# A change to a kernel

A Trainium2 kernel in raw Bass. Each change is traced through the code before it is run; then its result is given, and at the end why.

## The inputs

From the reference program:

~~~python
kernel_name = 'mk_decoder_preln_d2_seqx_r8_edf5b8'
~~~

The reference program's inputs, by name, type and shape:

~~~text
x: float32 [64, 64, 128]
ctx_1024: float32 [64, 64, 128]
L0_attn_wq: float32 [128, 128]
L0_attn_bq: float32 [128]
L0_attn_wk: float32 [128, 128]
L0_attn_bk: float32 [128]
L0_attn_wv: float32 [128, 128]
L0_attn_bv: float32 [128]
L0_attn_wo: float32 [128, 128]
L0_attn_bo: float32 [128]
L0_xattn_igate_kernel: float32 [384, 4]
L0_xattn_igate_bias: float32 [4]
L0_xattn_fgate_kernel: float32 [384, 4]
L0_xattn_fgate_bias: float32 [4]
L0_xattn_outnorm_scale: float32 [128]
L0_ffn_sW1: float32 [1, 128, 512]
L0_ffn_sb1: float32 [1, 512]
L0_ffn_sW2: float32 [1, 512, 128]
L0_ffn_sb2: float32 [1, 128]
L0_ffn_rW1: float32 [15, 128, 256]
L0_ffn_rb1: float32 [15, 256]
L0_ffn_rW2: float32 [15, 256, 128]
L0_ffn_rb2: float32 [15, 128]
L0_ffn_gW: float32 [128, 15]
L0_ffn_gb: float32 [15]
L1_attn_Wq: float32 [128, 128]
L1_attn_Wk: float32 [128, 128]
L1_attn_Wv: float32 [128, 128]
L1_attn_Wo: float32 [128, 128]
L1_xattn_gamma_x: float32 [128]
L1_xattn_beta_x: float32 [128]
L1_xattn_gamma_l: float32 [128]
L1_xattn_beta_l: float32 [128]
L1_xattn_Wq: float32 [128, 512]
L1_xattn_Wkv: float32 [128, 1024]
L1_xattn_Wo: float32 [512, 128]
L1_ffn_phi: float32 [128, 64, 32]
L1_ffn_W: float32 [64, 128, 128]
L1_ffn_b: float32 [64, 128]
~~~

## The kernel

This version passes the check below. Parts that the changes do not touch are left out, as marked.

~~~python
from contextlib import ExitStack
import numpy as np
import concourse.bass as bass
from concourse import mybir
from concourse.alu_op_type import AluOpType as ALU
ACT = mybir.ActivationFunctionType
F32 = mybir.dt.float32
BF16 = mybir.dt.bfloat16
F32R = mybir.dt.float32r
AX = mybir.AxisListType.X
P = 128
B, S, D = 64, 64, 128
NT = B * S // P
PER = P // S
LN_EPS = 1e-5
GATES = 64
def has(k, n=NT):
# ... lines 18 to 60 left out
def load_and_norm(nc, g, io):
# ... lines 62 to 64 left out
    with Mem(nc, "ld") as m:
        ctx = m.sb("ctx", [P, R, D])
# ... lines 67 to 69 left out
        xn = m.sb("xn", [P, R, D])
        cn = m.sb("cn", [P, R, D])
# ... lines 72 to 157 left out
class Norm:
    def __init__(self, m, g, levels, x_made, keep=False):
# ... lines 160 to 164 left out
        self.xn = m.sb("n_xn", [P, 2, levels, D])
# ... lines 166 to 222 left out
def attention(nc, g, io, layer):
# ... lines 224 to 226 left out
    with Mem(nc, f"at{layer}") as m:
# ... lines 228 to 232 left out
        if rope:
            table = m.sb("table", [P, 4, S])
            cols = m.sb("cols", [P, 5])
            bo = m.sb("bo", [P, D])
            loads += [(table[:, :, :], io["c_rope8"].rearrange("p (a s) -> p a s", a=4)), (cols[:, :], io["w0_cols"]),
                      (bo[:, :], io["w0_bo"].rearrange("(a d) -> a d", a=1).to_broadcast([P, D]))]
# ... lines 239 to 248 left out
        p_qk, p_v, p_o, p_y = m.ps("p_qk"), m.ps("p_v"), m.ps("p_o"), m.ps("p_y")
        p_s = [m.ps(f"p_s{i}") for i in range(2)]
# ... lines 251 to 254 left out
        s_done, maxed, exped, centred, c_exped = (m.sem(n) for n in ("s_done", "maxed", "exped", "centred", "c_exped"))
        summed, inverted, probs_ready = m.sem("summed"), m.sem("inverted"), m.sem("probs_ready")
# ... lines 257 to 269 left out
        def _(pe):
# ... lines 271 to 273 left out
            def turn(t, u):
# ... lines 275 to 285 left out
                if has(k):
# ... lines 287 to 291 left out
                    pe.matmul(p_y[:, 0:D], oT[:, u % 2, :], w["wo"][:, :], start=True, stop=True).then_inc(y_done, 1)
# ... lines 293 to 327 left out
                if has(k):
                    if has(t - 2):
                        pe.wait_ge(x_made, t - 1)
                    norm.pe_transpose(pe, k, v, p_y[:, P:2 * P])
                k, v = t + 2, (u + 2) % R
                if has(k):
                    pe.wait_ge(q_ready, k + 1)
                    pe.wait_ge(kblk_ready, k + 1)
                    for hf in range(2):
                        if has(k - 1):
                            pe.wait_ge(centred if hf else exped, k)
                        pe.matmul(p_s[hf][:, :], pick[:, :], bias[:, hf * half:(hf + 1) * half], start=True, stop=False)
                        for b in range(PER):
                            mm = pe.matmul(p_s[hf][S * b:S * b + S, :], qT[:, v, b * S:(b + 1) * S],
# ... lines 342 to 345 left out
        def _(dve):
            dve.memset(vblk[:, :, :, :, :], 0.0).then_inc(zeroed, 1)
            dve.wait_ge(consts_in, 16 * len(loads))
            def turn(t, u):
                k, v = t + 1, (u + 1) % R
                if has(k):
                    scores = [p_s[hf][:, :].rearrange("p (h k) -> p h k", h=HH) for hf in range(2)]
# ... lines 353 to 359 left out
                    dve.tensor_tensor(pr[:, v, half:].rearrange("p (h k) -> p h k", h=HH), scores[1],
                                      col_bc(small[:, v, 0, HH:NH], S), ALU.add).then_inc(centred, 1)
                k = t - 2
                if has(k):
# ... lines 364 to 368 left out
                    dve.tensor_tensor(x, p_y[:, 0:D], x, ALU.add).then_inc(x_made, 1)
# ... lines 370 to 373 left out
                if has(k):
                    dve.wait_ge(c_exped, k + 1)
                    dve.tensor_reduce(small[:, v, 1, HH:NH], pr[:, v, half:].rearrange("p (h k) -> p h k", h=HH), AX, ALU.add).then_inc(summed, 1)
# ... lines 377 to 388 left out
                if has(k):
                    dve.wait_ge(summed, k + 1)
# ... lines 391 to 428 left out
        def _(act):
            act.wait_ge(consts_in, 16 * len(loads))
            act.wait_ge(zeroed, 1)
            def turn(t, u):
# ... lines 433 to 441 left out
                if has(k):
# ... lines 443 to 445 left out
                    for h in range(HH):
                        op = act.activation(pr[:, v, h * S:(h + 1) * S], p_s[0][:, h * S:(h + 1) * S], ACT.Exp,
                                            bias=small[:, v, 0, h:h + 1], accum_out=small[:, v, 1, h:h + 1])
                    op.then_inc(exped, 1)
                    act.wait_ge(centred, k + 1)
# ... lines 451 to 482 left out
                if has(t - 2 - levels):
                    norm.act_copy(act, t - 2 - levels, p_y[:, P:2 * P])
            turns(act, turn, first, last, R, head=2, tail=2)
MH, MD = 4, 32
def mlstm(nc, g, io, keep=True):
    R = 4
    W = MH * S
    with Mem(nc, "ml") as m:
# ... lines 491 to 494 left out
        scale = m.sb("scale", [P, D])
        gate_loads = [(wg[:, a, :], io["w_mgates"][a * D:(a + 1) * D, :]) for a in range(3)]
        loads = [(bg[:, :], io["w_mbias"].rearrange("(a d) -> a d", a=1).to_broadcast([P, 2 * MH])),
                 (same[:, :], io["c_same"]), (tri[:, :], io["c_tri"]), (diag[:, :], io["c_diag"]), (causal[:, :], io["c_causal"]),
                 (scale[:, :], io["w_mscale"].rearrange("(a d) -> a d", a=1).to_broadcast([P, D]))]
# ... lines 500 to 513 left out
        cc = m.sb("cc", [P, 2, MH, S])
# ... lines 515 to 710 left out
        def _(act):
# ... lines 712 to 717 left out
            def turn(t, u):
# ... lines 719 to 747 left out
                if has(k):
# ... lines 749 to 752 left out
                    act.activation(hs[:, v].rearrange("p h d -> p (h d)"), p_h[v][:, 0:D], ACT.Copy).then_inc(h_copied, 1)
# ... lines 754 to 762 left out
def experts(nc, g, io):
# ... lines 764 to 768 left out
    with Mem(nc, "ff") as m:
        b1, b2 = m.sb("b1", [P, NC_FF]), m.sb("b2", [NE + 1, D])
# ... lines 771 to 774 left out
        w1h, w2h = m.sb("w1h", [P, NC_FF, P], F32R), m.sb("w2h", [P, NC_FF, D], F32R)
        w1l, w2l = m.sb("w1l", [P, NC_FF, P], F32R), m.sb("w2l", [P, NC_FF, D], F32R)
# ... lines 777 to 808 left out
        p_y, p_t, p_n, p_q = m.ps("p_y"), m.ps("p_t"), m.ps("p_n"), m.ps("p_q")
        consts_in, zeroed = m.sem("consts_in"), m.sem("zeroed")
        w1_done, gelud, scaled, h_used, b_done = (m.sem(n) for n in ("w1_done", "gelud", "scaled", "h_used", "b_done"))
        y_done, y_copied, yt_done, x_made = (m.sem(n) for n in ("y_done", "y_copied", "yt_done", "x_made"))
# ... lines 813 to 849 left out
        def _(pe):
            pe.wait_ge(consts_in, 16 * len(loads))
            pe.wait_ge(zeroed, 3)
            def turn(t, u):
                on, nxt, old = live(t), live(t + 1), live(t - 1)
                def second(t, u, c):
                    wait_split(pe, t, c)
                    q = slot(u, c)
                    pe.matmul(p_y[:, :], w2h[:, c, :], hh[:, q, :], start=c == 0, stop=False)
                    pe.matmul(p_y[:, :], w2h[:, c, :], hl[:, q, :], start=False, stop=False)
                    pe.matmul(p_y[:, :], w2l[:, c, :], hh[:, q, :], start=False, stop=False).then_inc(h_used, 1)
                for c in range(NC_FF):
                    if on:
# ... lines 863 to 882 left out
                        if c == LAG and live(t - 1):
                            pe.wait_ge(y_copied, t)
                        if c >= LAG:
                            second(t, u, c - LAG)
                    if old and c < LAG:
                        second(t - 1, (u - 1) % R, NC_FF - LAG + c)
                        if c == LAG - 1:
                            pe.matmul(p_y[:, :], b2[:, :], gT[:, (u - 1) % R, :], start=False, stop=True).then_inc(y_done, 1)
# ... lines 891 to 909 left out
                    if c == AT_YT and old:
                        pe.wait_ge(y_copied, t)
# ... lines 912 to 1007 left out
        def _(act):
# ... lines 1009 to 1016 left out
            def turn(t, u):
                on, nxt, old = live(t), live(t + 1), live(t - 1)
                for c in range(NC_FF):
# ... lines 1020 to 1027 left out
                    if c == LAG and old:
# ... lines 1029 to 1031 left out
                        act.activation(yT[:, :], p_y[:, :], ACT.Copy).then_inc(y_copied, 1)
# ... lines 1033 to 1064 left out
def cross_attention(nc, g, io):
    R = 4
    K = 2 * S
    with Mem(nc, "xa") as m:
        wq, wk, wks, wv = (m.sb(n, [P, XH * XD]) for n in ("wq", "wk", "wks", "wv"))
        wo = m.sb("wo", [P, XU, D])
# ... lines 1071 to 1084 left out
        p_s = [m.ps(f"p_s{i}") for i in range(2)]
        p_t, p_o, p_y = m.ps("p_t"), m.ps("p_o"), m.ps("p_y")
# ... lines 1087 to 1107 left out
        def _(pe):
# ... lines 1109 to 1111 left out
            def scores(k, v, b):
# ... lines 1113 to 1117 left out
                for i in range(XU):
                    mm = pe.matmul(p_s[b][:, i * K:(i + 1) * K], qblk[:, v, i, b, :, :].rearrange("p h q -> p (h q)"),
# ... lines 1120 to 1129 left out
            def turn(t, u):
# ... lines 1131 to 1178 left out
                if has(t - 1):
                    norm.pe_transpose(pe, t - 1, (u - 1) % 2, p_y[:, P:2 * P])
                if has(t):
# ... lines 1182 to 1185 left out
                    for i in range(XU):
                        mm = pe.matmul(p_y[:, 0:D], oT[:, u % 2, i, :], wo[:, i, :], start=i == 0, stop=i == XU - 1)
# ... lines 1188 to 1190 left out
        def _(dve):
# ... lines 1192 to 1196 left out
            def greatest(k, v, b):
                if has(k):
# ... lines 1199 to 1201 left out
                    dve.tensor_reduce(sm[:, v, b, 0, :], p_s[b][:, :].rearrange("p (i k) -> p i k", i=XU), AX, ALU.max,
# ... lines 1203 to 1209 left out
            def turn(t, u):
# ... lines 1211 to 1232 left out
                if has(t - 1):
# ... lines 1234 to 1236 left out
                    dve.tensor_tensor(x, p_y[:, 0:D], x, ALU.add).then_inc(x_made, 1)
# ... lines 1238 to 1260 left out
        def _(act):
# ... lines 1262 to 1265 left out
            def exps(k, v, b):
                if has(k):
# ... lines 1268 to 1270 left out
                    for i in range(XU):
                        act.activation(pr[:, v, b, i, :], p_s[b][:, i * K:(i + 1) * K], ACT.Exp, bias=sm[:, v, b, 0, i:i + 1],
                                       accum_out=sm[:, v, b, 1, i:i + 1]).then_inc(exped, 1)
            def turn(t, u):
# ... lines 1275 to 1285 left out
                        act.activation(kT[:, v, 2 * i:2 * i + 2, :, 1, :].rearrange("p i b k -> p (i b) k"),
                                       pj[1 + i][:, :].rearrange("p (n c k) -> p n c k", c=2, k=S)[:, :, 1, :], ACT.Copy).then_inc(k_lat, 1)
                    if has(t - 2):
                        act.wait_ge(pv_done, t - 1)
                    for b in range(PER):
                        act.wait_ge(v_done, PER * k + b + 1)
                        act.activation(vv[:, (u + 2) % 4, b, :], pj[1 + b][:, :], ACT.Copy).then_inc(v_ready, 1)
                k, v = t + 1, (u + 1) % 2
                for b in range(PER):
                    if has(t):
                        act.wait_ge(pt_done, PER * t + b + 1)
                        if has(t - 2):
                            act.wait_ge(pv_done, t - 1)
                        act.activation(pT[:, u % 2, b].rearrange("p i k -> p (i k)"), p_t[:, :], ACT.Copy).then_inc(pt_copied, 1)
                exps(t + 1, (u + 1) % 2, 0)
                if has(t):
                    act.wait_ge(pv_done, t + 1)
                    if has(t - 2):
                        act.wait_ge(y_done, t - 1)
                    act.activation(oT[:, u % 2].rearrange("p i q -> p (i q)"), p_o[:, :], ACT.Copy).then_inc(oT_copied, 1)
                if has(t - 1):
                    norm.act_copy(act, t - 1, p_y[:, P:2 * P])
                exps(t + 1, (u + 1) % 2, 1)
            turns(act, turn, first, last, R)
SN, SP = 64, 32
CW = 256
CN = CW // SP
CQ = CW // P
CHUNKS = SN * SP // CW
TU = 2
UNITS = NT // TU
NU = CHUNKS * UNITS
LOWEST = -3e38
PIECES = 8
def phi_chunks(io):
    return io["L1_ffn_phi"].rearrange("d n p -> d (n p)").rearrange("d (c s) -> c d s", c=CHUNKS)
def soft_experts(nc, g, io, out):
    LEAD_LOGITS, LEAD_COMB, LEAD_EXP, LEAD_TURN, LEAD_NORM = 18, 10, 9, 9, 1
    RING_L, RING_C = 36, 20
    E1 = D + 2
    phi_d = phi_chunks(io)
    x_kept = nc.dram_tensor("x_kept", (P, NT, D), F32, kind="Internal").ap()
    w_d = io["w_soft"].rearrange("c d n e -> c d (n e)")
    b_d = io["L1_ffn_b"].rearrange("(c j i) e -> c i j e", c=CHUNKS, i=P // SP)
    out_d = out.rearrange("(t b) s d -> (b s) t d", b=PER)
    xnT = g["xnT"]
    with Mem(nc, "sm") as m:
        combT = m.sb("combT", [P, RING_C, CQ, TU, P])
        logits = m.sb("logits", [P, RING_L, TU, CW])
        acc = m.sb("acc", [P, NT, D + 1])
        xn = m.sb("xn", [P, NT, D])
        phi, w, wb = g["phi"], m.sb("w", [P, 2, CN, D]), m.sb("wb", [P, 2, CQ, D])
        fold = m.sb("fold", [P, P])
        top, peak, other = m.sb("top", [P, TU, CW]), m.sb("peak", [P, 2, CW]), m.sb("other", [S, CW])
        zsum, rz = m.sb("zsum", [P, 2, TU, CW]), m.sb("rz", [P, CW])
        comb = m.sb("comb", [P, 2, TU, CW])
        sT = m.sb("sT", [P, 2, TU, PER, CW])
        yy = m.sb("yy", [P, 2, TU * PER, CQ, E1])
        rmax, nmax, decay = m.sb("rmax", [P, 2, NT]), m.sb("nmax", [P, CHUNKS + 1, NT]), m.sb("decay", [P, CHUNKS, NT])
        total = m.sb("total", [P, NT])
        p_l = [m.ps(f"p_l{i}") for i in range(2)]
        p_s = [m.ps(f"p_s{i}") for i in range(2)]
        p_y = [m.ps(f"p_y{i}") for i in range(2)]
        p_o = [m.ps(f"p_o{i}") for i in range(2)]
        fold_in, x_in, kept, stored = m.sem("fold_in"), m.sem("x_in"), m.sem("kept"), m.sem("stored")
        phi_in, w_in = m.sems("phi_in", 2), m.sems("w_in", 2)
        set_up, xt_done, xt_copied = m.sem("set_up"), m.sem("xt_done"), m.sem("xt_copied")
        l_done, row_maxed, topped, l_copied = (m.sem(n) for n in ("l_done", "row_maxed", "topped", "l_copied"))
        peak_step, nmax_made, decay_made, decayed = (m.sem(n) for n in ("peak_step", "nmax_made", "decay_made", "decayed"))
        combed, turned, turn_copied = m.sem("combed"), m.sem("turned"), m.sem("turn_copied")
        centred, exped, summed, z_done, rz_made, normed = (
            m.sem(n) for n in ("centred", "exped", "summed", "z_done", "rz_made", "normed"))
        s_done, s_copied, y_done, y_copied, o_done, acc_made = (
            m.sem(n) for n in ("s_done", "s_copied", "y_done", "y_copied", "o_done", "acc_made"))
        total_made, averaged, out_made = m.sem("total_made"), m.sem("averaged"), m.sem("out_made")
        used = range(min(USED), max(USED) + 1)
        USED.clear()
        x_back = xnT[:, :].rearrange("p (t d) -> p t d", d=D)
        def pair(i, lead):
            p = i + lead
            return (2 * p, 2 * p + 1) if 0 <= p < NU // 2 else ()
        def parts(j):
            return j // UNITS, j % UNITS
        def fold_of(i):
            p = i + LEAD_NORM
            return p * 2 // UNITS if 0 <= p < NU // 2 and p * 2 % UNITS == 0 else None
        steps = range(-LEAD_LOGITS, NU // 2 + 1)
        with nc.Block() as block:
            @block.sync
            def _(sync):
                sync.sem_clear(used)
        with nc.Block() as block:
            @block.sync
            def _(sync):
                def phi_load(c):
                    sync.wait_ge(l_done, UNITS * (c - 1))
                    sync.dma_start(phi[:, c % 2, :], phi_d[c]).then_inc(phi_in[c % 2], 16)
                def w_load(c):
                    if c >= 2:
                        sync.wait_ge(y_done, 2 * UNITS * (c - 1))
                        sync.wait_ge(y_copied, 2 * UNITS * (c - 1))
                    sync.dma_start(w[:, c % 2, :, :].rearrange("p n e -> p (n e)"), w_d[c]).then_inc(w_in[c % 2], 16)
                    for i in range(P // SP):
                        sync.dma_start(wb[SP * i:SP * (i + 1), c % 2, :, :],
                                       b_d[c:c + 1, i, :, :].to_broadcast([SP, CQ, D])).then_inc(w_in[c % 2], 16)
                sync.dma_start(x_kept[:, :, :], g["xs"][:, :, :]).then_inc(kept, 16)
                sync.dma_start(fold[:, :], io["c_fold"]).then_inc(fold_in, 16)
                w_load(0)
                w_load(1)
                for c in range(2, CHUNKS + 2):
                    if c < CHUNKS:
                        phi_load(c)
                    if 4 <= c:
                        w_load(c - 2)
                sync.wait_ge(l_done, NU)
                sync.wait_ge(xt_done, NT // 4)
                sync.wait_ge(kept, 16)
                sync.dma_start(x_back, x_kept[:, :, :]).then_inc(x_in, 16)
                n = UNITS // PIECES
                for i in range(PIECES):
                    tiles = slice(i * n * TU, (i + 1) * n * TU)
                    sync.wait_ge(out_made, (i + 1) * n * TU)
                    sync.dma_start(out_d[:, tiles, :], acc[:, tiles, 0:D]).then_inc(stored, 16)
                sync.wait_ge(stored, 16 * PIECES)
            @block.tensor
            def _(pe):
                for i in steps:
                    c = fold_of(i)
                    if c is not None:
                        if c == 0:
                            pe.wait_ge(fold_in, 16)
                        pe.wait_ge(summed, UNITS * (c + 1))
                        pe.wait_ge(l_copied, min(2 * (i + LEAD_LOGITS), NU))
                        for a in range(TU):
                            mm = pe.matmul(p_l[1][:, 0:CW], fold[:, :], zsum[:, c % 2, a, :], start=a == 0, stop=a == TU - 1)
                        mm.then_inc(z_done, 1)
                    for j in pair(i, 0):
                        bank = (p_s, p_o)[j % 2]
                        if j == 0:
# ... lines 1425 to 1431 stand in the diff
                        for a in range(TU):
                            for b in range(PER):
                                half = slice(b * S, (b + 1) * S)
                                mm = pe.matmul(bank[b][:, a * CW:(a + 1) * CW], xn[half, (j % UNITS) * TU + a, :],
                                               logits[half, j % RING_L, a, :], start=True, stop=True)
                        mm.then_inc(s_done, 1)
                    for h in range(2):
                        for j in pair(i, LEAD_LOGITS)[h:h + 1]:
                            c, u = parts(j)
                            if u == 0 and c >= 2:
                                pe.wait_ge(phi_in[c % 2], 16 * (c // 2))
                            if j > 1:
                                pe.wait_ge(l_copied, j - 1)
                            if h == 1 and fold_of(i) is not None:
                                pe.wait_ge(rz_made, fold_of(i) + 1)
                            for a in range(TU):
                                t = u * TU + a
                                mm = pe.matmul(p_l[h][:, a * CW:(a + 1) * CW], xnT[:, t * P:(t + 1) * P], phi[:, c % 2, :], start=True, stop=True)
                            mm.then_inc(l_done, 1)
                        for j in pair(i, LEAD_TURN)[h:h + 1]:
                            pe.wait_ge(combed, j + 1)
# ... lines 1453 to 1459 stand in the diff
                                                      comb[:, j % 2, a, q * P:(q + 1) * P], g["ident"][:, :])
                            mm.then_inc(turned, 1)
                    n = i + LEAD_LOGITS
                    if n < NT // 4:
                        bank = (p_s + p_o)[n % 4]
                        if n >= 4:
                            pe.wait_ge(xt_copied, n - 3)
                        for q in range(4):
                            t = 4 * n + q
                            mm = pe.transpose(bank[:, q * P:(q + 1) * P], xnT[:, t * P:(t + 1) * P], g["ident"][:, :])
                        mm.then_inc(xt_done, 1)
                    for j in pair(i, 0):
                        c, u = parts(j)
# ... lines 1473 to 1487 stand in the diff
                        pe.wait_ge(y_copied, 2 * (j + 1))
                        for a in range(TU):
                            for q in range(CQ):
                                for b in range(PER):
                                    mm = pe.matmul(p_o[j % 2][b * S:(b + 1) * S, a * E1:a * E1 + D + 1], combT[:, j % RING_C, q, a, b * S:(b + 1) * S],
                                                   yy[:, j % 2, a * PER + b, q, 0:D + 1], start=q == 0, stop=q == CQ - 1)
                        mm.then_inc(o_done, 1)
            @block.vector
            def _(dve):
                def add_up(j):
                    c, u = parts(j)
                    dve.wait_ge(o_done, j + 1)
                    if u == 0:
                        dve.wait_ge(decayed, c + 1)
                    if c > 0:
                        dve.wait_ge(acc_made, TU * (j - UNITS + 1))
                    for a in range(TU):
                        t = u * TU + a
                        dve.scalar_tensor_tensor(acc[:, t, :], acc[:, t, :], decay[:, c, t:t + 1], p_o[j % 2][:, a * E1:a * E1 + D + 1],
                                                 ALU.mult, ALU.add).then_inc(acc_made, 1)
                    if c == CHUNKS - 1:
                        tiles = slice(u * TU, (u + 1) * TU)
                        dve.wait_ge(acc_made, TU * (j + 1))
                        dve.reciprocal(total[:, tiles], acc[:, tiles, D:D + 1].rearrange("p t a -> p (t a)")).then_inc(total_made, 1)
                        if u == 0:
                            dve.wait_ge(x_in, 16)
                        dve.wait_ge(total_made, u + 1)
                        for a in range(TU):
                            t = u * TU + a
                            dve.scalar_tensor_tensor(acc[:, t, 0:D], acc[:, t, 0:D], total[:, t:t + 1], x_back[:, t, :],
                                                     ALU.mult, ALU.add).then_inc(out_made, 1)
                dve.memset(nmax[:, 0, :], -LOWEST).then_inc(set_up, 1)
                dve.memset(acc[:, :, :], 0.0).then_inc(set_up, 1)
                dve.memset(yy[:, :, :, :, D:D + 1], 1.0).then_inc(set_up, 1)
                dve.wait_ge(set_up, 3)
                for i in steps:
                    for j in pair(i, -1)[1:]:
                        add_up(j)
                    c = fold_of(i)
                    if c is not None:
                        dve.wait_ge(z_done, c + 1)
                        if c > 0:
                            dve.wait_ge(normed, UNITS * c)
                        dve.reciprocal(rz[:, :], p_l[1][:, 0:CW]).then_inc(rz_made, 1)
                    for j in pair(i, LEAD_NORM):
                        dve.wait_ge(rz_made, j // UNITS + 1)
                        dve.wait_ge(summed, j + 1)
                        here = logits[:, j % RING_L, :, :]
                        dve.tensor_tensor(here, here, row_bc(rz[:, :], TU), ALU.mult).then_inc(normed, 1)
                    for j in pair(i, LEAD_LOGITS):
                        c, u = parts(j)
                        both = p_l[j % 2][:, :].rearrange("p (a s) -> p a s", a=TU)
                        dve.wait_ge(l_done, j + 1)
                        if u == 0 and c >= 2:
                            dve.wait_ge(nmax_made, c - 1)
# ... lines 1543 to 1571 stand in the diff
                            if j == 0:
                                dve.wait_ge(kept, 16)
                            dve.tensor_copy(combT[:, j % RING_C, :, :, :].rearrange("p q a t -> p (q a t)"), p_y[j % 2][:, :]).then_inc(turn_copied, 1)
                    for j in pair(i, 0):
                        c, u = parts(j)
                        for a in range(TU):
                            dve.wait_ge(y_done, 2 * j + a + 1)
# ... lines 1579 to 1590 stand in the diff
                        z = zsum[:, c % 2, :, :]
                        pool.wait_ge(exped, j + 1)
                        if u == 0:
                            if c >= 2:
                                pool.wait_ge(z_done, c - 1)
                            pool.tensor_copy(z, logits[:, j % RING_L, :, :]).then_inc(summed, 1)
                        else:
                            pool.wait_ge(summed, j)
                            pool.tensor_tensor(z, z, logits[:, j % RING_L, :, :], ALU.add).then_inc(summed, 1)
# ... lines 1600 to 1605 stand in the diff
                        pool.tensor_tensor(here, here, row_bc(peak[:, c % 2, :], TU), ALU.subtract).then_inc(centred, 1)
            @block.scalar
            def _(act):
                def exp_here(j):
                    act.wait_ge(centred, j + 1)
                    here = logits[:, j % RING_L, :, :].rearrange("p a s -> p (a s)")
                    act.activation(here, here, ACT.Exp).then_inc(exped, 1)
                def turn_copy(j):
                    if j >= UNITS:
                        act.wait_ge(turned, j + 1)
                        if j >= RING_C:
                            act.wait_ge(o_done, j - RING_C + 1)
                        act.activation(combT[:, j % RING_C, :, :, :].rearrange("p q a t -> p (q a t)"), p_y[j % 2][:, :], ACT.Copy).then_inc(turn_copied, 1)
                for i in steps:
                    for j in pair(i, LEAD_EXP)[:1]:
                        exp_here(j)
                    for j in pair(i, 0):
                        act.wait_ge(s_done, j + 1)
                        if j >= 2:
                            act.wait_ge(y_done, 2 * (j - 1))
                        for b in range(PER):
                            act.activation(sT[:, j % 2, :, b, :], (p_s, p_o)[j % 2][b][:, :].rearrange("p (a s) -> p a s", a=TU), ACT.Copy).then_inc(s_copied, 1)
                    for j in pair(i, LEAD_TURN)[:1]:
                        turn_copy(j)
                    for j in pair(i, LEAD_EXP)[1:]:
                        exp_here(j)
                    for j in pair(i, LEAD_TURN)[1:]:
                        turn_copy(j)
                    for j in pair(i, LEAD_COMB):
                        c, u = parts(j)
                        if u == 0:
                            act.wait_ge(nmax_made, c + 1)
                            act.wait_ge(decay_made, c + 1)
                            act.activation(decay[:, c, :], decay[:, c, :], ACT.Exp).then_inc(decayed, 1)
                        act.wait_ge(l_copied, j + 1)
                        if j >= 2:
                            act.wait_ge(turned, j - 1)
                        for a in range(TU):
                            t = u * TU + a
                            op = act.activation(comb[:, j % 2, a, :], logits[:, j % RING_L, a, :], ACT.Exp, bias=nmax[:, c + 1, t:t + 1])
                        op.then_inc(combed, 1)
                    n = i + LEAD_LOGITS
                    if n < NT // 4:
                        act.wait_ge(xt_done, n + 1)
                        act.activation(xn[:, 4 * n:4 * n + 4, :].rearrange("p t d -> p (t d)"), (p_s + p_o)[n % 4][:, :], ACT.Copy).then_inc(xt_copied, 1)
                    for j in pair(i, LEAD_LOGITS):
                        act.wait_ge(topped, j + 1)
                        if j >= RING_L:
                            act.wait_ge(s_done, j - RING_L + 1)
                        act.activation(logits[:, j % RING_L, :, :].rearrange("p a s -> p (a s)"), p_l[j % 2][:, :], ACT.Copy).then_inc(l_copied, 1)
def program(nc, io, out):
    USED.clear()
    with Mem(nc, "g") as m:
        g = {}
        g["ident"] = m.sb("ident", [P, P])
        g["gbx"] = m.sb("gbx", [P, 2])
        g["gbl"] = m.sb("gbl", [P, 2])
        g["neghalf"] = m.sb("neghalf", [P, 4])
        g["eps"] = m.sb("eps", [P, 4])
        g["gate"] = m.sb("gate", [P, GATES])
        g["carries"] = 0
        g["xnT"] = m.sb("xnT", [P, NT * P])
        g["phi"] = m.sb("phi", [P, 2, CW])
        with Mem(nc, "early") as early:
            g["xs"] = early.sb("xs", [P, NT, D])
            g["ctxT"] = early.sb("ctxT", [P, NT * P])
            g["cnT"] = early.sb("cnT", [P, NT * P])
            load_and_norm(nc, g, io)
            attention(nc, g, io, 0)
            mlstm(nc, g, io)
            clear_semaphores(nc)
            experts(nc, g, io)
            attention(nc, g, io, 1)
            clear_semaphores(nc)
            cross_attention(nc, g, io)
        soft_experts(nc, g, io, out)
def shape_constants():
    p = np.arange(P)
    k = np.arange(S)
    later = k[None, :] > (p % S)[:, None]
    c = {"c_ident": np.eye(P)}
    c["c_heads"] = (p // HD)[:, None] == np.arange(NH)[None, :]
    c["c_causal"] = np.where(later, -1e9, 0.0)
    slopes = (2.0 ** (-8.0 * np.arange(1, NH + 1) / NH)).astype(np.float32)
# ... lines 1690 to 1726 left out
def kernel(**inputs):
# ... lines 1728 to 1733 left out
    swap = np.arange(D) ^ 1
# ... lines 1735 to 1753 left out
    arrays["w_soft"] = a["L1_ffn_W"].reshape(CHUNKS, CN, D, D).transpose(0, 2, 1, 3)
# ... lines 1755 to 1758 left out
    out = nc.dram_tensor("out_x", (B, S, D), F32, kind="ExternalOutput").ap()
# ... lines 1760 to 1762 left out
~~~

## The check

Each version is built for the chip and then run in the instruction-level simulator with its race detector on. The run must end, and the outputs must be finite and agree with the reference within bounds. A version can fail by a data race, a semaphore race, a deadlock, NaN or inf, wrong values, a read of memory that it has not written, or a refusal by the build. The simulator fills memory that was never written with NaN and refuses most reads of bytes that still belong to an earlier tile. The race detector takes semaphore waits and drains, with what follows from them, as order. Queue order serves between TensorE's matmuls and transposes, except in the row-tile case below; on another engine it does not order a compute instruction's write after an earlier compute instruction's read, whatever the distance. It also counts as data races, when nothing orders them, two engines on one PSUM bank and 32-partition quadrant, reads included; two matmuls from different row tiles of one tiling mode into one bank and quadrant; and two Pool instructions in which different Q7 cores both read or both write the same 16 partitions, the cores being counted from each operand's start partition. A wait on an engine's compute instruction covers its earlier compute instructions. Most reads of SBUF or PSUM bytes last written under another tensor's name are refused, padding included.

## Change 1, to the kernel above

~~~diff
--- before.py
+++ after.py
@@ -1425,7 +1425,7 @@
                             pe.wait_ge(xt_copied, NT // 4)
                         if j % 2 == 0:
                             if j > 0:
-                                pe.wait_ge(s_copied, 2 * (j - 1))
+                                pe.wait_ge(y_copied, 2 * j)
                         elif j > 1:
                             pe.wait_ge(acc_made, TU * (j - 1))
                         pe.wait_ge(normed, j + 1)
@@ -1453,7 +1453,7 @@
                             if j > 1:
                                 pe.wait_ge(turn_copied, j - 1)
                             if i > 0:
-                                pe.wait_ge(y_copied, 4 * min(i, NU // 2))
+                                pe.wait_ge(y_copied, 4 * (i - 1) + 2)
                             for q in range(CQ):
                                 for a in range(TU):
                                     mm = pe.transpose(p_y[h][:, (q * TU + a) * P:(q * TU + a + 1) * P],
@@ -1473,15 +1473,14 @@
                         if u == 0:
                             pe.wait_ge(w_in[c % 2], 16 * (1 + P // SP) * (c // 2 + 1))
                         pe.wait_ge(s_copied, 2 * (j + 1))
-                        pe.wait_ge(turn_copied, min(2 * (i + LEAD_TURN) + 2, NU))
                         for a in range(TU):
-                            if j > 0:
-                                pe.wait_ge(y_copied, 2 * (j - 1) + a + 1)
+                            if j % 2 == 0:
+                                pe.wait_ge(turn_copied, min(2 * (i + LEAD_TURN) + a + 1, NU))
                             for b in range(PER):
                                 for q in range(CQ):
                                     for k in range(P // SP):
                                         n_ = (P // SP) * q + k
-                                        mm = pe.matmul(p_y[a][SP * k:SP * (k + 1), (b * CQ + q) * D:(b * CQ + q + 1) * D],
+                                        mm = pe.matmul((p_y, p_s)[j % 2][a][SP * k:SP * (k + 1), (b * CQ + q) * D:(b * CQ + q + 1) * D],
                                                        sT[:, j % 2, a, b, n_ * SP:(n_ + 1) * SP], w[:, c % 2, n_, :], start=True, stop=True)
                             mm.then_inc(y_done, 1)
                     for j in pair(i, 0):
@@ -1543,29 +1542,18 @@
                         dve.tensor_reduce(rmax[:, c % 2, u * TU:(u + 1) * TU], both, AX, ALU.max, negate=True).then_inc(row_maxed, 1)
                         if u == 0:
                             if c > 0:
-                                dve.wait_ge(peak_step, 4 * c)
+                                dve.wait_ge(peak_step, 4 * (c - 1) + 1)
                             dve.tensor_copy(top[:, :, :], both).then_inc(topped, 1)
                         else:
                             dve.wait_ge(topped, j)
                             dve.tensor_tensor(top[:, :, :], both, top[:, :, :], ALU.max).then_inc(topped, 1)
                         if u == UNITS - 1:
-                            pk = peak[:, c % 2, :]
                             dve.wait_ge(row_maxed, j + 1)
                             if c > 0:
                                 dve.wait_ge(nmax_made, c)
                             dve.tensor_tensor(nmax[:, c + 1, :], nmax[:, c, :], rmax[:, c % 2, :], ALU.min).then_inc(nmax_made, 1)
-                            dve.wait_ge(topped, j + 1)
-                            if c >= 2:
-                                dve.wait_ge(centred, UNITS * (c - 1))
-                            dve.tensor_tensor(pk, top[:, 0, :], top[:, 1, :], ALU.max).then_inc(peak_step, 1)
                             dve.wait_ge(nmax_made, c + 1)
                             dve.tensor_tensor(decay[:, c, :], nmax[:, c + 1, :], nmax[:, c, :], ALU.subtract).then_inc(decay_made, 1)
-                            dve.wait_ge(peak_step, 4 * c + 1)
-                            dve.tensor_copy(other[:, :], pk[S:P, :]).then_inc(peak_step, 1)
-                            dve.wait_ge(peak_step, 4 * c + 2)
-                            dve.tensor_tensor(pk[0:S, :], pk[0:S, :], other[:, :], ALU.max).then_inc(peak_step, 1)
-                            dve.wait_ge(peak_step, 4 * c + 3)
-                            dve.tensor_copy(pk[S:P, :], pk[0:S, :]).then_inc(peak_step, 1)
                     for j in pair(i, LEAD_TURN):
                         if j < UNITS:
                             dve.wait_ge(turned, j + 1)
@@ -1579,12 +1567,24 @@
                             if j >= 2:
                                 dve.wait_ge(o_done, j - 1)
                             dve.tensor_tensor(yy[:, j % 2, a * PER:(a + 1) * PER, :, 0:D],
-                                              p_y[a][:, :].rearrange("p (b q e) -> p b q e", b=PER, q=CQ),
+                                              (p_y, p_s)[j % 2][a][:, :].rearrange("p (b q e) -> p b q e", b=PER, q=CQ),
                                               wb[:, c % 2, :, :].unsqueeze(1).to_broadcast([P, PER, CQ, D]), ALU.add).then_inc(y_copied, 1)
                     for j in pair(i, 0)[:1]:
                         add_up(j)
             @block.gpsimd
             def _(pool):
+                def fold_peak(c):
+                    pk = peak[:, c % 2, :]
+                    pool.wait_ge(topped, UNITS * (c + 1))
+                    if c >= 2:
+                        pool.wait_ge(centred, UNITS * (c - 1))
+                    pool.tensor_tensor(pk, top[:, 0, :], top[:, 1, :], ALU.max).then_inc(peak_step, 1)
+                    pool.wait_ge(peak_step, 4 * c + 1)
+                    pool.tensor_copy(other[:, :], pk[S:P, :]).then_inc(peak_step, 1)
+                    pool.wait_ge(peak_step, 4 * c + 2)
+                    pool.tensor_tensor(pk[0:S, :], pk[0:S, :], other[:, :], ALU.max).then_inc(peak_step, 1)
+                    pool.wait_ge(peak_step, 4 * c + 3)
+                    pool.tensor_copy(pk[S:P, :], pk[0:S, :]).then_inc(peak_step, 1)
                 for i in steps:
                     for j in pair(i, LEAD_EXP):
                         c, u = parts(j)
@@ -1600,6 +1600,7 @@
                     for j in pair(i, LEAD_COMB):
                         c, u = parts(j)
                         if u == 0:
+                            fold_peak(c)
                             pool.wait_ge(peak_step, 4 * (c + 1))
                         pool.wait_ge(combed, j + 1)
                         here = logits[:, j % RING_L, :, :]
~~~

### Trace

1. Hunks in order.
 - PE, scores `s`, even j: the wait becomes `y_copied >= 2*j`. Banks p_s.
 - PE, turn: the wait becomes `y_copied >= 4*(i-1)+2`. Banks p_y.
 - PE, y product: the `y_copied` wait goes, `turn_copied` is split by `a` and asked only for even j, and odd j writes p_s[a].
 - DVE, logits: the top copy waits `peak_step >= 4*(c-1)+1`, and the four peak instructions with their waits go.
 - DVE, yy: odd j reads p_s[a].
 - Pool: `fold_peak(c)` holds the four instructions on top, peak and other, called at u == 0 of LEAD_COMB.

2. Numbers. NT = 32, UNITS = 16, CHUNKS = 8, NU = 128, steps -18..64. At step i: s and y for j = 2i, 2i+1; turns for 2i+18, 2i+19; combs for 2i+20, 2i+21; logits for 2i+36, 2i+37. `y_copied` rises by 2 per j, so after j it is 2(j+1).

3. Is p_s free when s of even j writes it? The last user is now y of j-1. Its second DVE copy makes `y_copied` 2j, exactly what is awaited: j = 2 waits 4, j = 64 waits 128, j = 126 waits 252. The ACT reads of s of j-2 in p_s are covered too, because PE passed `s_copied >= 2*(j+1)` in the previous step before its y products. j = 0 keeps `xt_copied >= 8`, which covers the transposes that used p_s and p_o. The new wait adds no blocking: PE closed step i-1 with `pe.wait_ge(y_copied, 2 * (j + 1))` for j = 2i-1, value 4i.

4. Does y of odd j overwrite scores still being read in p_s? At j = 2i+1 PE waits `s_copied >= 4i+4`. ACT increments twice per j, so both p_s reads for 2i and both p_o reads for 2i+1 are over. At i = 0, j = 1, the value is 4. The s matmuls contract over 64-row halves and y over 128 rows, but this wait separates them, and `y_copied` separates them the other way. Every matmul into p_s has start=True and accumulates nothing, so cleared written-bits do not matter. The y columns end at 4*128 = 512, the width s already fills. Closed.

5. Is p_y free when y of even j writes it? Three users matter. Earlier y: j-2, covered by `y_copied >= 2j` at the s stage of this step. Turns: 2i+18 uses p_y[0], 2i+19 uses p_y[1]. For a = 0, `turn_copied >= 2*(i+9)+1` covers turn 2i+18; a = 1 covers 2i+19. At i = 0 the values are 19 and 20; at i = 54, 127 and 128; later 128. While y writes p_y[0], ACT may still read p_y[1], another bank. Closed.

6. Does a turn overwrite y in p_y? Turns at step i follow even y of j = 2i-2, whose second copy makes `y_copied` 4(i-1)+2. Odd y of 2i-1 no longer lies there. At i = 1 the wait is 2. Turns stop at i = 54, so the dropped min never exceeds what is produced.

7. Could the new `turn_copied` values be met by different increments? DVE increments for j < 16, ACT from 16. Copy 15 (DVE, step -2) and copy 16 (ACT, step -1) could look unordered. Before turn 17, PE waits `rz_made >= 1` in h = 1, since fold_of(-1) = 0. That reciprocal follows copy 15 on DVE, so the wait for 16 is settled, and later increments are ACT's. The new waits start at 19. Closed.

8. Odd y is no longer preceded by a `turn_copied` wait. o reads combT of j = 2i or 2i+1, turned nine steps earlier; the even wait of the same step is at least min(2i+20, 128), which covers it. yy is still protected by `o_done >= j-1`, and DVE reads the bank PE wrote, both by `(p_y, p_s)[j % 2][a]`, after `y_done >= 2j+a+1`.

9. o writes p_o[j%2] after PE has passed `s_copied >= 4i+4`; odd s still waits `acc_made >= TU*(j-1)`. Unchanged and closed.

10. Pool fold, reads of top. The first instruction waits `topped >= 16(c+1)`: 16 for c = 0, 64 for c = 3, 128 for c = 7. DVE overwrites top at chunk c+1, u == 0, after `peak_step >= 4c+1`, which is the completion of that one instruction. No other fold instruction reads top. The DVE write after its own previous topped instruction is ordered through the same chain: DVE topped, Pool, peak_step, DVE.

11. Pool chain. Op 1 writes pk, op 2 waits 4c+1 and copies pk[64:128] to other, op 3 waits 4c+2, op 4 waits 4c+3, and centring waits 4c+4. Ops 2 and 4 shift partitions: counted from the operand starts, core 0 reads 64-79 in op 2 and writes 64-79 in op 4, where full-width instructions use core 4. Is a neighbour unordered? Op 2's wait on op 1 covers every earlier Pool instruction, the zsum adds included. Op 4 waits on op 3, and the next Pool instruction waits on op 4. Overwriting `other` is ordered after the preceding chunk's op 3 by op 2's wait. Closed.

12. peak[c%2] was last read by centring of chunk c-2; `centred >= UNITS*(c-1)` covers all 16(c-1) of them. For c = 2 that is 16. peak_step has Pool as its only incrementer, each increment ordered by the next wait.

13. Legality. top, peak and other are all SBUF fp32; starts are 0 or 64. Op 3's inputs both start at 0. Max is among the elementwise operations the Trainium skill's GPSIMD page compares for that engine, only advising VectorE for speed. Nothing on Pool touches PSUM.

14. Does DVE waiting on Pool close a cycle? DVE takes the top copy of chunk c at step 8c-18; Pool runs fold_peak(c-1) in the same step, after both summed instructions. For c = 3, i = 6: Pool needs exped 31 and 32. ACT's second exp follows turn_copy(30), which needs PE's h = 0 turn. Before that turn PE needs `y_copied` 24 (step 5), `acc_made >= 24` (add_up(11), first in DVE step 6), `l_copied >= 47` (step 5) and combed 31 (step 5). Neither ACT nor PE needs DVE's step-6 top copy by then. Centred 31 and 32 come from Pool step 5. `topped >= 48` was reached in DVE step 5. No cycle.

15. At fold steps, i = 7 say, PE h = 1 needs `rz_made`, which DVE issues before its logits and which needs z from summed of step 6. For c = 1, i = -10: no exps exist yet, and topped 16 comes from step -11. For c = 2, i = -2: exps 14 and 15 have no ACT turn_copy before them. The last fold, c = 7 at i = 46, is awaited only by Pool. Closed.

16. Did the removed DVE waits protect anything else? rmax reuse has `nmax_made >= c-1`; nmax has `nmax_made >= c`; decay has `nmax_made >= c+1`; rz has `normed`. None relied on peak_step or centred. PE reuse of p_l waits l_copied, and ACT's copy waits topped, which covers the row maximum as an earlier DVE instruction.

17. Weighing: no fault was found. The riskiest new access is odd y into p_s against the scores before and after it, closed by `pe.wait_ge(s_copied, 2 * (j + 1))` and `pe.wait_ge(y_copied, 2 * j)`. Next is the partition-shifted Pool chain, closed by its peak_step waits. The forecast is a pass.

Verdict before the run: it passes the check (chance of passing: 90 in 100).

### Result

The version was refused by the build.

~~~text
AssertionError: tensor_tensor on nc.gpsimd: max with in0 dt.float32, in1 dt.float32 and out dt.float32 has no Pool-engine datapath: with a floating-point out the Pool engine runs only pow, or add, subtract and mult on floating-point inputs (neuron-cc: NCC_IBIR766 "the Pool engine only supports pow/add/subtract/mult for float TensorTensor", or NCC_IXCG966 / NCC_IXCG083 when in0 is a 32- or 64-bit integer); use nc.vector.tensor_tensor
  line 1682, in program: soft_experts(nc, g, io, out)
  line 1574, in soft_experts: @block.gpsimd
  line 1603, in _: fold_peak(c)
  line 1581, in fold_peak: pool.tensor_tensor(pk, top[:, 0, :], top[:, 1, :], ALU.max).then_inc(peak_step, 1)
~~~

## Trying a fix

The build refuses a `tensor_tensor` with `ALU.max` on `nc.gpsimd` with fp32 inputs and output: the floating-point Pool operations it names are pow, add, subtract and mult. Line 1581 is the first `pool.tensor_tensor` of the new `fold_peak`; its third instruction is the same slip, hidden behind it. Both copies are no max, and the zsum add and centring subtract are allowed. A repair can put both maxes on VectorE and keep the copies on Pool. The first fits the last logits of a chunk, step 8c-11. The second needs Pool's copy from step 8c-10; waited for one step earlier it would hold back the DVE copies behind `y_copied`, so it goes to the same step 8c-10. Pool's first copy then lacks an order after the zsum adds, whose cores differ: `summed >= UNITS * c` supplies it.

~~~diff
--- before.py
+++ after.py
@@ -1553,6 +1553,18 @@
                                 dve.wait_ge(nmax_made, c)
                             dve.tensor_tensor(nmax[:, c + 1, :], nmax[:, c, :], rmax[:, c % 2, :], ALU.min).then_inc(nmax_made, 1)
+                            dve.wait_ge(topped, j + 1)
+                            if c > 0:
+                                dve.wait_ge(peak_step, 4 * c)
+                            if c >= 2:
+                                dve.wait_ge(centred, UNITS * (c - 1))
+                            dve.tensor_tensor(peak[:, c % 2, :], top[:, 0, :], top[:, 1, :], ALU.max).then_inc(peak_step, 1)
                             dve.wait_ge(nmax_made, c + 1)
                             dve.tensor_tensor(decay[:, c, :], nmax[:, c + 1, :], nmax[:, c, :], ALU.subtract).then_inc(decay_made, 1)
+                    for j in pair(i, LEAD_COMB):
+                        c, u = parts(j)
+                        if u == 0:
+                            pk = peak[:, c % 2, :]
+                            dve.wait_ge(peak_step, 4 * c + 2)
+                            dve.tensor_tensor(pk[0:S, :], pk[0:S, :], other[:, :], ALU.max).then_inc(peak_step, 1)
                     for j in pair(i, LEAD_TURN):
                         if j < UNITS:
@@ -1576,12 +1588,8 @@
                 def fold_peak(c):
                     pk = peak[:, c % 2, :]
-                    pool.wait_ge(topped, UNITS * (c + 1))
-                    if c >= 2:
-                        pool.wait_ge(centred, UNITS * (c - 1))
-                    pool.tensor_tensor(pk, top[:, 0, :], top[:, 1, :], ALU.max).then_inc(peak_step, 1)
+                    if c > 0:
+                        pool.wait_ge(summed, UNITS * c)
                     pool.wait_ge(peak_step, 4 * c + 1)
                     pool.tensor_copy(other[:, :], pk[S:P, :]).then_inc(peak_step, 1)
-                    pool.wait_ge(peak_step, 4 * c + 2)
-                    pool.tensor_tensor(pk[0:S, :], pk[0:S, :], other[:, :], ALU.max).then_inc(peak_step, 1)
                     pool.wait_ge(peak_step, 4 * c + 3)
                     pool.tensor_copy(pk[S:P, :], pk[0:S, :]).then_inc(peak_step, 1)
~~~

No max remains on Pool. `peak_step` still rises by four per chunk, in the order DVE, Pool, DVE, Pool, each increment behind a wait for the one before; `peak_step >= 4 * c` joins the chunks. The new risk is a cycle at step 8c-10: Pool's copy needs exps 16c-2 and 16c-1, which rest on the preceding step's `y_copied` and on `add_up`, first in the DVE step. The shifted Pool copies have not yet been built. A pass is likely. Chance of passing: 85 in 100.

The patched version passed the check.

The run confirms that the build and the check accept the patched version; it was not run on a chip. The patch cures the fault and keeps the `p_s` part of the change and both peak copies on Pool. It gives up two of the four moved instructions. No run tested the added `summed` wait alone. `peak_step >= 4 * c` is margin: the exps after centring already lead, through `l_copied` and `l_done`, to that max.

## Why change 1 failed

The deciding rule comes from the message: a `tensor_tensor` on Pool is refused by its ALU operation together with its dtypes, before any order is looked at. Before the change both maxima were `dve.tensor_tensor`, and the `tensor_tensor` calls printed on Pool used only `ALU.add` and `ALU.subtract`. The third instruction of `fold_peak` would have been refused by the same rule (not run).

On a chip. The build refuses this version, so no program exists and nothing reaches a chip.

The trace in hindsight. Step 13 went wrong. It says "Max is among the elementwise operations the Trainium skill's GPSIMD page compares for that engine, only advising VectorE for speed." That page's engine-selection row sends "Elementwise add/mul/max on a tile" to VectorE and gives speed as the reason. Advice against a use was taken as proof that the use is legal.

The printed code offered a warning: every printed `pool.tensor_tensor` before the change used `ALU.add` or `ALU.subtract`, while every printed `ALU.max` in `soft_experts` stood on `dve`. The operation was new to that engine, yet for its legality step 13 had only that row.

Step 11 holds for the version it traced, but it rests on Pool's first copy waiting for a Pool instruction. In the patched version that wait is for a VectorE instruction, so the order after the zsum adds has to be supplied anew. Step 17 inherits the error of step 13 by ranking a bank reuse as the main risk.

To carry over. When a `tensor_tensor` moves from VectorE to Pool, check its ALU operation together with its dtypes before any semaphore. With a floating-point output, as the message puts it, the Pool engine runs only pow, or add, subtract and mult on floating-point inputs, so a `tensor_tensor` with `ALU.max` in float32 stays on VectorE. When it moves back, recount which orders a wait on it had supplied, since that wait also covered the earlier Pool instructions.
